# A change to a kernel

A Trainium2 kernel in raw Bass for eight cores. Each change is traced through the code before it is run; then its result is given, and at the end why.

## The inputs

From the reference program:

~~~python
kernel_name = 'mk_macaron_d1_jaxref_1024_85dbb9'
def setup_inputs(seed: int = 0):
    np.random.seed(seed)
    _w = jnp.asarray
    def _L0_attn_setup():
        import jax, jax.numpy as jnp
        import numpy as np
        key = jax.random.key(seed)
        kx, kt = jax.random.split(key)
        b, n, d = (4, 4096, 1024)
        x = jax.random.normal(kx, (b, n, d), dtype=jnp.float32)
        t = jax.random.normal(kt, (n, d), dtype=jnp.float32)
        return {'x': x, 't': t}
    _L0_attn_in = _L0_attn_setup()
    def _L0_ffn_setup():
        import jax, jax.numpy as jnp
        import numpy as np
        DIM = 1024
        HIDDEN = 3072
        SCALE = 1.0 / 127.0
        def _dequant(w_int, dtype):
            return w_int.astype(dtype) * jnp.asarray(SCALE, dtype)
        key = jax.random.key(seed)
        k_x, k_g, k_u, k_d = jax.random.split(key, 4)
        x = jax.random.normal(k_x, (4, 2048, DIM), dtype=jnp.float32)
        w_gate = jax.random.randint(k_g, (HIDDEN, DIM), -127, 128, dtype=jnp.int32)
        w_up = jax.random.randint(k_u, (HIDDEN, DIM), -127, 128, dtype=jnp.int32)
        w_down = jax.random.randint(k_d, (DIM, HIDDEN), -127, 128, dtype=jnp.int32)
        return {'x': x, 'w_gate': w_gate, 'w_up': w_up, 'w_down': w_down}
    _L0_ffn_in = _L0_ffn_setup()
    _d = {
        "L0_attn_x": _L0_attn_in["x"],
        "L0_attn_t": _L0_attn_in["t"],
        "L0_ffn_w_gate": _L0_ffn_in["w_gate"],
        "L0_ffn_w_up": _L0_ffn_in["w_up"],
        "L0_ffn_w_down": _L0_ffn_in["w_down"],
    }
    _x0 = _d["L0_attn_x"]
    _d["L0_attn_x"] = jax.random.normal(jax.random.fold_in(jax.random.key(seed), 1), (8, 8192, 1024), dtype=_x0.dtype)
    del _x0
    return _d
~~~

## The kernel

This version passes the check below. Parts that the changes do not touch are left out, as marked.

~~~python
import contextlib
import math
import numpy as np
import ml_dtypes
import concourse.bass as bass
import concourse.mybir as mybir
from concourse.bass_utils import run_bass_kernel_spmd
F32 = mybir.dt.float32
BF16 = mybir.dt.bfloat16
I32 = mybir.dt.int32
AF = mybir.ActivationFunctionType
ALU = mybir.AluOpType
SEQ, DIM, HID, KLEN = 8192, 1024, 3072, 4096
P = 128
SCALE = float(np.float32(1.0 / 127.0))
EPS = 1e-5
MAGIC = 0x5F3759DF
NTILE = SEQ // P
NBLK = NTILE // 4
NCH = DIM // P
NHT = HID // P
# ... lines 22 to 28 stand in the diff
def _host_constants():
    p = np.arange(P)
    n1p = 2 * (p & 63) + (p >> 6)
    s = np.arange(NS)
# ... lines 33 to 38 stand in the diff
    a = 2 * np.pi * np.outer(n, n) / P
    c_w = np.concatenate([np.cos(a), np.sin(a)], axis=1)
    th = 2 * np.pi * (s[:, None, None] + 0.5) * (n[None, :, None] + 128 * np.arange(64)[None, None, :]) / NFFT
# ... lines 42 to 48 stand in the diff
    def up(self, ins):
        ins.then_inc(self.sem, 1)
        self.n += 1
class Kernel:
    def __init__(self):
# ... lines 54 to 60 stand in the diff
        self.out_h = d("out", [NTILE, P, DIM], F32, kind="ExternalOutput").ap()
        self.s_w = {k: d("s_w" + k, [P, NHT * DIM], BF16, kind="Internal").ap() for k in "gud"}
        self.s_that = d("s_that", [NGRP, P, 2 * NS * P], BF16, kind="Internal").ap()
        self.s_x1 = d("s_x1", [NGRP, P, 64, P], BF16, kind="Internal").ap()
        self.s_win = d("s_win", [NGRP, P, 64, P], BF16, kind="Internal").ap()
        self.s_x2 = d("s_x2", [NTILE, P, DIM], BF16, kind="Internal").ap()
        self.place()
    def at(self, name, cols, dtype, off):
        size = cols * (2 if dtype == BF16 else 4)
        assert off % 64 == 0 and off >= 17408 and off + size <= 229368, (name, off, size)
        return self.nc.alloc_sbuf_tensor_at(name, [P, cols], dtype, offset=off).ap()
    def place(self):
        self.w = {"g": self.at("wg_sb", NHT * DIM, BF16, 17408),
                  "u": self.at("wu_sb", NHT * DIM, BF16, 66560),
                  "d": self.at("wd_sb", NHT * DIM, BF16, 115712)}
        self.hid = self.at("hid", NHT * 512, BF16, 164864)
        self.xb = [self.at("xb0", 4 * DIM, BF16, 203776), self.at("xb1", 4 * DIM, BF16, 189440)]
        self.lnout = [self.at(f"lnout{i}", DIM, BF16, 197632 + 2048 * i) for i in range(3)]
        self.res = [self.at(f"res{i}", 512, F32, 197632 + 2048 * i) for i in range(3)]
        self.ln = self.at("ln", 4 * DIM, BF16, 211968)
        self.xnT = self.at("xnT", NCH * 512, BF16, 220160)
        self.bst = [self.at("bst0", 4 * 12, F32, 228352), self.at("bst1", 4 * 12, F32, 228544)]
        self.mv = [self.at("mv0", 8, F32, 228736), self.at("mv1", 8, F32, 228800)]
# ... lines 84 to 100 stand in the diff
        self.wi = self.at("wi_sb", 2 * P, BF16, 226496)
    def build(self):
        nc = self.nc
        with contextlib.ExitStack() as st:
            self.pair = [st.enter_context(nc.psum_tensor(f"pair{i}", [P, 1024], F32)) for i in range(4)]
            self.pb = [self.pair[i // 2][:, (i % 2) * 512:(i % 2 + 1) * 512] for i in range(8)]
# ... lines 107 to 117 stand in the diff
            self.fs = {}
# ... lines 119 to 132 stand in the diff
                block.vector(self.vector_program)
                block.scalar(self.scalar_program)
                block.gpsimd(self.gpsimd_program)
                block.sync(self.sync_program)
        return nc
    def gpsimd_program(self, g):
# ... lines 139 to 154 stand in the diff
        for i in range(2, NBLK):
            g.wait_ge(s["x1_out"], 64 * (i - 1))
            g.wait_ge(s["l2"], 4 * (i - 1))
            self.load_x(g, i)
        for grp in range(NGRP):
            if grp == 0:
                g.wait_ge(s["x1_out"], 64 * NBLK)
                g.wait_ge(s["down"], 8 * NBLK)
# ... lines 163 to 167 left out
            for q in range(4):
                g.wait_ge(self.c_x2, I2E * grp + 4 * (q + 1))
                g.dma_start(out=self.s_x2.rearrange("j p d -> p j d")[:, 16 * q:16 * q + 16, grp * P:(grp + 1) * P],
                            in_=self.x1[:, 16 * q * P:16 * (q + 1) * P].rearrange("p (j c) -> p j c", j=16)
                            ).then_inc(self.x2_out[q], 16)
    def load_x(self, g, i):
        g.dma_start(out=self.xb[i % 2].rearrange("p (j c) -> p j c", j=4),
                    in_=self.xw[4 * i:4 * i + 4, :, :].rearrange("j p c -> p j c")
                    ).then_inc(self.fs["f1"]["x_in%d" % (i % 2)], 16)
    def cast_weight(self, g, k, q):
        n = NHT * DIM // WCH
# ... lines 179 to 194 stand in the diff
        s = self.fs["f3"]
        for slot in range(3):
            sy.wait_ge(s["o%d" % slot], 16 * ((8 * NBLK - slot + 2) // 3))
    def transposes(self, sy, tag, i):
        s = self.fs[tag]
        xt = self.xnT.rearrange("p (c s) -> p c s", c=NCH)
        if i:
            sy.wait_ge(s["up"], NHT * i)
        for k in range(4):
            sy.wait_ge(s["ln"], 4 * i + k + 1)
            sy.dma_start_transpose(xt[:, :, k * P:(k + 1) * P], self.ln[:, k * DIM:(k + 1) * DIM]
                                   ).then_inc(s["tr"], 16)
    def ffn_sync(self, sy, tag):
        s = self.fs[tag]
        f1 = tag == "f1"
        if not f1:
            sy.wait_ge(self.c_i2, I2E * NGRP)
            self.load_x2(sy, 0)
            self.transposes(sy, tag, 0)
            n = NHT * DIM // WCH
            for q in range(WCH):
                if q == 3:
                    for piece in range(4):
                        sy.wait_ge(self.x2_out[piece], 16 * NGRP)
# ... lines 219 to 221 left out
        for i in range(NBLK):
            if f1 and i:
                self.store_ln2(sy, i - 1)
            if f1 and i == 1:
                n = NHT * DIM // WCH
                for k in "gud":
                    for q in range(WCH):
                        sy.wait_ge(self.w_in[k][q], 16)
                        sy.dma_start(out=self.s_w[k][:, q * n:(q + 1) * n], in_=self.w[k][:, q * n:(q + 1) * n]
                                     ).then_inc(self.w_dump, 16)
            if i + 1 < NBLK:
                self.transposes(sy, tag, i + 1)
            if f1 and i == NBLK - 1:
                sy.wait_ge(s["up"], NHT * NBLK)
# ... lines 236 to 246 stand in the diff
                if not f1:
                    sy.wait_ge(s["ev"], m + 1)
                    sy.dma_start(out=self.out_h[4 * i + k // 2, :, (k % 2) * 512:(k % 2 + 1) * 512],
# ... lines 250 to 257 stand in the diff
                     in_=self.s_x2[4 * i:4 * i + 4, :, :].rearrange("j p d -> p j d")).then_inc(self.fs["f3"]["x_in%d" % (i % 2)], 16)
    def store_ln2(self, sy, i):
        s = self.fs["f1"]
        for k in range(4):
            m = 4 * i + k
            sy.wait_ge(s["l2"], m + 1)
            sy.dma_start(out=self.s_win.rearrange("g p j c -> p j g c")[:, m, :, :],
# ... lines 265 to 289 stand in the diff
        n = NHT * DIM // WCH
        sy.wait_ge(self.c_s2, S2E * NGRP)
# ... lines 292 to 352 stand in the diff
        w_in = self.w_in if f1 else self.w_back
        wg = self.w["g"].rearrange("p (h c q) -> p h c q", h=NHT, c=NCH)
        wu = self.w["u"].rearrange("p (h c q) -> p h c q", h=NHT, c=NCH)
        wd = self.w["d"].rearrange("p (h d) -> p h d", h=NHT)
        xt = self.xnT.rearrange("p (c s) -> p c s", c=NCH)
# ... lines 358 to 370 stand in the diff
            for ht in range(NHT):
                n = i * NHT + ht
                q = ht % 2
                if i == 0 and ht % 6 == 0:
                    t.wait_ge(w_in["g"][ht // 6], 16)
                if n >= 2:
                    t.wait_ge(s["silu"], n - 1)
                for c in range(NCH):
                    ins = t.matmul(pg[q][:, :], wg[:, ht, c, :], xt[:, c, :], start=(c == 0), stop=(c == NCH - 1))
                ins.then_inc(s["gate"], 1)
# ... lines 381 to 384 left out
                for c in range(NCH):
                    ins = t.matmul(pu[q][:, :], wu[:, ht, c, :], xt[:, c, :], start=(c == 0), stop=(c == NCH - 1))
                ins.then_inc(s["up"], 1)
            for k in range(8):
                m = 8 * i + k
                tt, dh = k // 2, k % 2
                if m >= 4:
                    t.wait_ge(s["ev"], m - 3)
                for hc in range(NHT):
                    if i == 0 and k == 0 and hc % 6 == 0:
                        t.wait_ge(w_in["d"][hc // 6], 16)
                    if k == 0 and hc == NHT - 2:
                        t.wait_ge(s["hid"], NHT * (i + 1))
# ... lines 398 to 451 stand in the diff
            pb = self.pb[4 + e % 4]
            if e >= 4:
                t.wait_ge(self.c_x2, I2E * grp + e - 3)
            for jq in range(4):
                for l in (0, 1):
                    n1 = 2 * (4 * e + jq) + l
                    ins = t.matmul(pb[64 * l:64 * l + 64, jq * P:(jq + 1) * P], hv[:, n1, :], zv[0:NR, n1, :],
                                   start=True, stop=True, tile_position=(0, 64 * l))
            ins.then_inc(self.c_i2, 1)
# ... lines 461 to 479 stand in the diff
        for grp in range(NGRP):
# ... lines 481 to 500 stand in the diff
        b = self.bst[which][:, 12 * k:12 * k + 12]
        st.up(v.bn_stats(b[:, 0:6], x[:, k * DIM:k * DIM + 512]))
# ... lines 503 to 513 stand in the diff
        st.up(v.tensor_scalar(y.bitcast(I32), y.bitcast(I32), -1, MAGIC, ALU.mult, ALU.add))
        for _ in range(3):
            v.wait_ge(self.vs, st.n)
            st.up(v.tensor_mul(tmp, y, y))
            v.wait_ge(self.vs, st.n)
            st.up(v.scalar_tensor_tensor(tmp, tmp, -0.5, vv, ALU.mult, ALU.mult))
            v.wait_ge(self.vs, st.n)
            st.up(v.scalar_tensor_tensor(y, tmp, 1.5, y, ALU.add, ALU.mult))
        v.wait_ge(self.vs, st.n)
    def apply(self, v, out, x, which, k):
        return v.tensor_scalar(out, x[:, k * DIM:(k + 1) * DIM], self.mv[which][:, 2 * k:2 * k + 1],
                               self.rs[which][:, k:k + 1], ALU.subtract, ALU.mult)
    def first_norm(self, v, tag, st):
        s = self.fs[tag]
# ... lines 528 to 530 left out
        self.rsqrt(v, st, 0)
        for k in range(4):
            self.apply(v, self.ln[:, k * DIM:(k + 1) * DIM], self.xb[0], 0, k).then_inc(s["ln"], 1)
    def ffn_vector(self, v, tag, st):
        s = self.fs[tag]
        f1 = tag == "f1"
        def ln2(i, k):
            m = 4 * i + k
            if m >= 3:
                v.wait_ge(s["o%d" % (m % 3)], 16 * (m // 3))
            self.apply(v, self.lnout[m % 3][:, :], self.xb[i % 2], 1, k).then_inc(s["l2"], 1)
        for i in range(NBLK):
            xn = self.xb[(i + 1) % 2]
            for ht in range(NHT):
# ... lines 545 to 547 left out
                v.wait_ge(s["up"], n + 1)
                v.tensor_mul(h, h, self.pb[2 + ht % 2][:, :]).then_inc(s["hid"], 1)
                if f1 and i and ht == 0:
                    self.rsqrt(v, st, 1)
                if f1 and i and 1 <= ht <= 4:
                    ln2(i - 1, ht - 1)
                if i + 1 < NBLK:
# ... lines 555 to 558 left out
                    if ht == 18:
                        self.rsqrt(v, st, 0)
                        v.wait_ge(s["tr"], 64 * (i + 1))
                    if 19 <= ht <= 22:
                        k = ht - 19
                        self.apply(v, self.ln[:, k * DIM:(k + 1) * DIM], xn, 0, k).then_inc(s["ln"], 1)
            x = self.xb[i % 2]
            for k in range(8):
                m = 8 * i + k
                xh = x[:, k * 512:(k + 1) * 512]
                v.wait_ge(s["down"], m + 1)
                if f1:
                    v.scalar_tensor_tensor(xh, self.pb[4 + k % 4][:, :], 0.5 * SCALE * SCALE, xh,
                                           ALU.mult, ALU.add).then_inc(s["ev"], 1)
# ... lines 573 to 641 stand in the diff
            s.wait_ge(self.x2_out[q], 16 * NGRP)
        self.ffn_scalar(s, "f3")
    def ffn_scalar(self, sc, tag):
        s = self.fs[tag]
        for n in range(NBLK * NHT):
            ht = n % NHT
# ... lines 648 to 670 stand in the diff
    if "nc" not in _NC:
        _NC["nc"] = Kernel().build()
# ... lines 673 to 683 stand in the diff
    base.update(_host_constants())
    in_maps = []
    for c in range(8):
        m = dict(base)
        m["xw"] = np.ascontiguousarray(tokens(x[c].astype(np.float32), 64).reshape(NTILE, P, DIM))
        in_maps.append(m)
    res = run_bass_kernel_spmd(_NC["nc"], in_maps, core_ids=list(range(8)))
    outs = []
    for c in range(8):
        o = res.results[c]["out"].reshape(64, 2, 64, DIM)
        outs.append(o.transpose(2, 0, 1, 3).reshape(SEQ, DIM))
    return np.stack(outs, axis=0).astype(np.float32)
~~~

## The check

Each version is built for the chip and then run in the instruction-level simulator with its race detector on. The run must end, and the outputs must be finite and agree with the reference within bounds. A version can fail by a data race, a semaphore race, a deadlock, NaN or inf, wrong values, a read of memory that it has not written, or a refusal by the build. The simulator fills memory that was never written with NaN and refuses most reads of bytes that still belong to an earlier tile.

## Change 1, to the kernel above

~~~diff
--- before.py
+++ after.py
@@ -22,7 +22,9 @@
 NGRP = NCH
 NFFT, NS, NR = 12288, 48, 96
 S1E = P // 8
-S2E = NS // 4
+S2E = 12
+NCK = 4
+CKW = 32 * 2 * NS
 I1E = P // 8
 I2E = 16
 WCH = 4
@@ -33,6 +35,7 @@
     n = np.arange(P)
     ang = 2 * np.pi * np.outer(p & 63, s + 0.5) / NR
     c_f = np.concatenate([np.cos(ang), -np.sin(ang)], axis=1)
+    c_t = c_f[64 * (p >> 6) + (p & 31)]
     g = np.exp(-2j * np.pi * (n1p[:, None, None] * (s[None, :, None] + 0.5) / NFFT
                               + n1p[:, None, None] * n[None, None, :] / P))
     c_g = np.stack([g.real, g.imag], axis=2)
@@ -42,7 +45,7 @@
     c_h = np.zeros((P, P, 64))
     c_h[0:NS], c_h[NS:NR] = (2.0 / NFFT) * np.cos(th), (-2.0 / NFFT) * np.sin(th)
     return {k: np.ascontiguousarray(v.reshape(P, -1)).astype(ml_dtypes.bfloat16)
-            for k, v in (("c_f", c_f), ("c_g", c_g), ("c_w", c_w), ("c_h", c_h))}
+            for k, v in (("c_f", c_f), ("c_t", c_t), ("c_g", c_g), ("c_w", c_w), ("c_h", c_h))}
 class Step:
     def __init__(self, sem):
         self.sem, self.n = sem, 0
@@ -54,7 +57,7 @@
         nc = self.nc = bass.Bass("TRN2", target_bir_lowering=False)
         d = nc.dram_tensor
         self.xw = d("xw", [NTILE, P, DIM], F32, kind="ExternalInput").ap()
-        self.tw = d("tw", [NGRP, 2, 32, 64 * P], F32, kind="ExternalInput").ap()
+        self.tw = d("tw", [NGRP, P, 64 * 64], F32, kind="ExternalInput").ap()
         self.w_h = {k: d("w" + k, [P, NHT * DIM], I32, kind="ExternalInput").ap() for k in "gud"}
         self.c_in = {k: d(k, list(v.shape), BF16, kind="ExternalInput").ap()
                      for k, v in _host_constants().items()}
@@ -84,17 +87,17 @@
         self.rs = [self.at("rs0", 4, F32, 228864), self.at("rs1", 4, F32, 228928)]
         self.var = [self.at("var0", 4, F32, 228992), self.at("var1", 4, F32, 229056)]
         self.tmp = [self.at("tmp0", 4, F32, 229120), self.at("tmp1", 4, F32, 229184)]
-        self.tg = self.at("tg_sb", NS * 2 * P, BF16, 115712)
-        self.tf = self.at("tf_sb", NR, BF16, 140288)
-        self.twin = self.at("twin", 64 * P, BF16, 140480)
-        self.tB = self.at("tB", P * 3 * NS, BF16, 156864)
-        self.tX = [self.at(f"tX{i}", 2048, BF16, 193792 + 4096 * i) for i in (0, 1)]
+        self.tg = self.at("tg_sb", NS * 2 * P, BF16, 103424)
+        self.tf = self.at("tf_sb", NR, BF16, 128000)
+        self.twin = self.at("twin", 64 * 64, BF16, 128192)
+        self.tB = self.at("tB", P * 3 * NS, BF16, 136384)
+        self.tX = self.at("tX", P * 2 * NS, BF16, 173248)
         self.g = self.at("g_sb", NS * 2 * P, BF16, 17408)
         self.f = self.at("f_sb", NR, BF16, 41984)
         self.B = self.at("B", P * 3 * NS, BF16, 42176)
         self.win = self.at("win", 64 * P, BF16, 79040)
-        self.T = [self.at(f"T{i}", 2048, BF16, 95424 + 4096 * i) for i in range(3)]
-        self.pq = [self.at("pq0", 2048, BF16, 115904), self.at("pq1", 2048, BF16, 120000)]
+        self.T = [self.at(f"T{i}", CKW, BF16, 95424 + 2 * CKW * i) for i in range(3)]
+        self.q = self.at("q", CKW, BF16, 113856)
         self.Z = self.at("Z", P * P, BF16, 124096)
         self.x1 = self.at("x1", 64 * P, BF16, 156864)
         self.yh = self.at("yh", 3 * NS * P + 64 * P, BF16, 173248)
@@ -107,11 +110,11 @@
             def sem(name):
                 return st.enter_context(nc.semaphore(name))
             self.vs = sem("vec_step")
-            self.tc_in, self.t_in = sem("tc_in"), sem("t_in")
+            self.tc_in, self.tg_in, self.t_in = sem("tc_in"), sem("tg_in"), sem("t_in")
             self.t_s1, self.t_s1v, self.t_s1s = sem("t_s1"), sem("t_s1v"), sem("t_s1s")
             self.t_neg, self.c_neg = sem("t_neg"), sem("c_neg")
             self.t_s2, self.t_s2v, self.t_s2s = sem("t_s2"), sem("t_s2v"), sem("t_s2s")
-            self.th_out = [sem("th_out0"), sem("th_out1")]
+            self.th_out = sem("th_out")
             self.w_in = {k: [sem(f"w{k}_in{q}") for q in range(WCH)] for k in "gud"}
             self.w_back = {k: [sem(f"w{k}_back{q}") for q in range(WCH)] for k in "gud"}
             self.w_dump = sem("w_dump")
@@ -119,14 +122,14 @@
             for t in ("f1", "f3"):
                 self.fs[t] = {k: sem(t + k) for k in (
                     "x_in0", "x_in1", "ln", "tr", "gate", "up", "silu", "hid", "down", "ev",
-                    "o0", "o1", "o2", "x1_out", "l2")}
+                    "o0", "o1", "o2", "x1_out", "l2", "last")}
             self.c_cst, self.c_hw = sem("c_cst"), sem("c_hw")
             self.win_in, self.x1_in = sem("win_in"), sem("x1_in")
             self.x2_out = [sem(f"x2_out{q}") for q in range(4)]
             self.th_in = [sem(f"th_in{i}") for i in range(3)]
-            self.c_s1, self.c_b = sem("c_s1"), sem("c_b")
+            self.c_s1, self.c_bs, self.c_bv = sem("c_s1"), sem("c_bs"), sem("c_bv")
             self.c_s2, self.c_x, self.c_mul = sem("c_s2"), sem("c_x"), sem("c_mul")
-            self.c_i1, self.c_zv, self.c_zs = sem("c_i1"), sem("c_zv"), sem("c_zs")
+            self.c_i1, self.c_z = sem("c_i1"), sem("c_z")
             self.c_i2, self.c_x2 = sem("c_i2"), sem("c_x2")
             with nc.Block() as block:
                 block.tensor(self.tensor_program)
@@ -139,16 +142,16 @@
         s = self.fs["f1"]
         for grp in range(NGRP):
             if grp:
-                g.wait_ge(self.t_s1, S1E * grp)
-            for l in (0, 1):
-                g.dma_start(out=self.twin[64 * l:64 * l + 32, :], in_=self.tw[grp, l, :, :]).then_inc(self.t_in, 16)
+                g.wait_ge(self.t_s1, 8 * grp)
+            g.dma_start(out=self.twin[:, :], in_=self.tw[grp, :, :]).then_inc(self.t_in, 16)
             if grp == 0:
                 self.load_x(g, 0)
             if grp < WCH:
                 self.cast_weight(g, "g", grp)
-                self.cast_weight(g, "u", grp)
-        for half in (0, 1):
-            g.wait_ge(self.th_out[half], 16 * 3 * NGRP)
+                if grp < WCH - 1:
+                    self.cast_weight(g, "u", grp)
+        g.wait_ge(self.th_out, 16 * NGRP)
+        self.cast_weight(g, "u", WCH - 1)
         self.load_x(g, 1)
         for q in range(WCH):
             self.cast_weight(g, "d", q)
@@ -179,16 +182,14 @@
         g.dma_start(out=self.w[k][:, q * n:(q + 1) * n], in_=self.w_h[k][:, q * n:(q + 1) * n]
                     ).then_inc(self.w_in[k][q], 16)
     def sync_program(self, sy):
-        sy.dma_start(out=self.tg[:, :], in_=self.c_in["c_g"][:, :]).then_inc(self.tc_in, 16)
-        sy.dma_start(out=self.tf[:, :], in_=self.c_in["c_f"][:, :]).then_inc(self.tc_in, 16)
-        for grp in range(NGRP):
-            for ck in range(6):
-                sy.wait_ge(self.t_s2v, 6 * grp + ck + 1)
-                sy.wait_ge(self.t_s2s, 6 * grp + ck + 1)
-                sy.dma_start(out=self.s_that[grp, :, ck * 2048:(ck + 1) * 2048], in_=self.tX[ck % 2][:, :]
-                             ).then_inc(self.th_out[ck % 2], 16)
-            if grp == 0:
+        sy.dma_start(out=self.tf[:, :], in_=self.c_in["c_t"][:, :]).then_inc(self.tc_in, 16)
+        sy.dma_start(out=self.tg[:, :], in_=self.c_in["c_g"][:, :]).then_inc(self.tg_in, 16)
+        for grp in range(NGRP):
+            if grp == 1:
                 self.transposes(sy, "f1", 0)
+            sy.wait_ge(self.t_s2v, S2E // 2 * (grp + 1))
+            sy.wait_ge(self.t_s2s, S2E // 2 * (grp + 1))
+            sy.dma_start(out=self.s_that[grp, :, :], in_=self.tX[:, :]).then_inc(self.th_out, 16)
         self.ffn_sync(sy, "f1")
         self.conv_sync(sy)
         self.ffn_sync(sy, "f3")
@@ -236,11 +237,20 @@
                 sy.wait_ge(self.w_dump, 16 * 3 * WCH)
                 sy.dma_start(out=self.g[:, :], in_=self.c_in["c_g"][:, :]).then_inc(self.c_cst, 16)
                 sy.dma_start(out=self.f[:, :], in_=self.c_in["c_f"][:, :]).then_inc(self.c_cst, 16)
+                for slot in range(3):
+                    sy.wait_ge(s["o%d" % slot], 16 * ((4 * (NBLK - 1) - slot + 2) // 3))
+                sy.dma_start(out=self.win[:, 0:60 * P], in_=self.s_win[0, :, 0:60, :].rearrange("p j c -> p (j c)")
+                             ).then_inc(self.win_in, 16)
             for k in range(8):
                 m = 8 * i + k
                 if f1 and k % 2 == 1:
                     j = 4 * i + k // 2
                     sy.wait_ge(s["ev"], m + 1)
+                    if i == NBLK - 1:
+                        sy.wait_ge(s["l2"], j + 1)
+                        sy.dma_start(out=self.s_win.rearrange("g p j c -> p j g c")[:, j, :, :],
+                                     in_=self.ln[:, (k // 2) * DIM:(k // 2 + 1) * DIM].rearrange(
+                                         "p (g c) -> p g c", g=NGRP)).then_inc(s["last"], 16)
                     sy.dma_start(out=self.s_x1.rearrange("g p j c -> p j g c")[:, j, :, :],
                                  in_=self.xb[i % 2][:, (k // 2) * DIM:(k // 2 + 1) * DIM].rearrange(
                                      "p (g c) -> p g c", g=NGRP)).then_inc(s["x1_out"], 16)
@@ -250,8 +260,6 @@
                                  in_=self.res[m % 3][:, :]).then_inc(s["o%d" % (m % 3)], 16)
             if not f1 and i + 2 < NBLK:
                 self.load_x2(sy, i + 2)
-        if f1:
-            self.store_ln2(sy, NBLK - 1)
     def load_x2(self, sy, i):
         sy.wait_ge(self.x2_out[i // 4], 16 * NGRP)
         sy.dma_start(out=self.xb[i % 2].rearrange("p (j d) -> p j d", j=4),
@@ -265,25 +273,23 @@
                          in_=self.lnout[m % 3].rearrange("p (g c) -> p g c", g=NGRP)).then_inc(s["o%d" % (m % 3)], 16)
     def conv_sync(self, sy):
         s = self.fs["f1"]
-        for slot in range(3):
-            sy.wait_ge(s["o%d" % slot], 16 * ((4 * NBLK - slot + 2) // 3))
-        self.load_win(sy, 0)
+        sy.wait_ge(s["last"], 64)
+        sy.dma_start(out=self.win[:, 60 * P:], in_=self.s_win[0, :, 60:64, :].rearrange("p j c -> p (j c)")
+                     ).then_inc(self.win_in, 16)
         sy.wait_ge(s["down"], 8 * NBLK)
         sy.wait_ge(s["tr"], 64 * NBLK)
-        for ck in range(3):
-            self.load_that(sy, 0, ck)
+        for n in range(3):
+            self.load_that(sy, n)
         sy.dma_start(out=self.yh[:, 3 * NS * P:], in_=self.c_in["c_h"][:, :]).then_inc(self.c_hw, 16)
         sy.dma_start(out=self.wi[:, :], in_=self.c_in["c_w"][:, :]).then_inc(self.c_hw, 16)
         sy.wait_ge(self.c_s1, S1E)
         self.load_win(sy, 1)
         for grp in range(NGRP):
-            for ck in range(3, 6):
-                sy.wait_ge(self.c_mul, 6 * grp + ck - 2)
-                self.load_that(sy, grp, ck)
-            if grp + 1 < NGRP:
-                for ck in range(3):
-                    sy.wait_ge(self.c_mul, 6 * grp + ck + 4)
-                    self.load_that(sy, grp + 1, ck)
+            for ck in range(NCK):
+                n = NCK * grp + ck
+                if n + 3 < NCK * NGRP:
+                    sy.wait_ge(self.c_mul, n + 1)
+                    self.load_that(sy, n + 3)
             if grp + 2 < NGRP:
                 sy.wait_ge(self.c_s1, S1E * (grp + 2))
                 self.load_win(sy, grp + 2)
@@ -292,61 +298,68 @@
         for q in range(WCH):
             sy.dma_start(out=self.w["g"][:, q * n:(q + 1) * n], in_=self.s_w["g"][:, q * n:(q + 1) * n]
                          ).then_inc(self.w_back["g"][q], 16)
-        sy.wait_ge(self.c_mul, 6 * NGRP)
+        sy.wait_ge(self.c_mul, NCK * NGRP)
         for q in range(WCH):
             sy.dma_start(out=self.w["u"][:, q * n:(q + 1) * n], in_=self.s_w["u"][:, q * n:(q + 1) * n]
                          ).then_inc(self.w_back["u"][q], 16)
     def load_win(self, sy, grp):
         sy.dma_start(out=self.win[:, :], in_=self.s_win[grp, :, :, :].rearrange("p j c -> p (j c)")
                      ).then_inc(self.win_in, 16)
-    def load_that(self, sy, grp, ck):
-        sy.dma_start(out=self.T[ck % 3][:, :], in_=self.s_that[grp, :, ck * 2048:(ck + 1) * 2048]
-                     ).then_inc(self.th_in[ck % 3], 16)
+    def load_that(self, sy, n):
+        grp, ck = n // NCK, NCK - 1 - n % NCK
+        sy.dma_start(out=self.T[n % 3][:, :], in_=self.s_that[grp, :, ck * CKW:(ck + 1) * CKW]
+                     ).then_inc(self.th_in[n % 3], 16)
     def tensor_program(self, t):
-        t.wait_ge(self.tc_in, 32)
+        t.wait_ge(self.tc_in, 16)
         for grp in range(NGRP):
             self.t_group_tensor(t, grp)
         self.ffn_tensor(t, "f1")
         t.wait_ge(self.c_cst, 32)
-        self.s1_tensor(t, 0)
+        for e in range(S1E):
+            self.s1_unit(t, 0, e)
         t.wait_ge(self.c_hw, 32)
         for grp in range(NGRP):
             self.s2_tensor(t, grp)
-            if grp + 1 < NGRP:
-                self.s1_tensor(t, grp + 1)
-            self.inverse_tensor(t, grp)
+            for e in range(I1E):
+                self.i1_unit(t, grp, e)
+                if grp + 1 < NGRP:
+                    self.s1_unit(t, grp + 1, e)
+            self.i2_tensor(t, grp)
         self.ffn_tensor(t, "f3")
     def t_group_tensor(self, t, grp):
         winv = self.twin.rearrange("p (j c) -> p j c", j=64)
         Bv = self.tB.rearrange("p (a k c) -> p a k c", a=3, c=P)
         gv = self.tg.rearrange("p (s a q) -> p s a q", s=NS, a=2)
-        t.wait_ge(self.t_in, 32 * (grp + 1))
-        for e in range(S1E):
-            pb = self.pair[2 + e % 2]
-            u = S1E * grp + e
+        t.wait_ge(self.t_in, 16 * (grp + 1))
+        for u in range(8):
+            half = [self.pair[2 * (u % 2)], self.pair[2 * (u % 2) + 1]]
             if u >= 2:
-                t.wait_ge(self.t_s1s if e % 2 == 0 else self.t_s1v, (u - 2) // 2 + 1)
-            for c in range(8 * e, 8 * e + 8):
-                o = (c % 8 // 4) * 512 + c % 4 * NR
-                for l in (0, 1):
-                    ins = t.matmul(pb[64 * l:64 * l + 64, o:o + NR], winv[64 * l:64 * l + 32, :, c],
-                                   self.tf[64 * l:64 * l + 32, :], start=True, stop=True,
-                                   tile_position=(64 * l, 64 * l))
+                t.wait_ge(self.t_s1s, 8 * grp + u - 1)
+                t.wait_ge(self.t_s1v, 8 * grp + u - 1)
+            elif grp:
+                t.wait_ge(self.t_s2s, S2E // 2 * (grp - 1) + 5 + u)
+                t.wait_ge(self.t_s2v, S2E // 2 * (grp - 1) + 5 + u)
+            for c in range(8):
+                o = (c // 4) * 512 + c % 4 * NR
+                for h in (0, 1):
+                    for l in (0, 1):
+                        r = 64 * l + 32 * h
+                        ins = t.matmul(half[h][64 * l:64 * l + 64, o:o + NR], winv[r:r + 32, :, 8 * u + c],
+                                       self.tf[r:r + 32, :], start=True, stop=True, tile_position=(r, 64 * l))
             ins.then_inc(self.t_s1, 1)
+        if grp == 0:
+            t.wait_ge(self.tg_in, 16)
         for e in range(S2E):
-            u = S2E * grp + e
             if e in (0, 3):
                 t.wait_ge(self.t_neg, 2 * grp + (1 if e == 0 else 2))
-            if u >= 2:
-                t.wait_ge(self.t_s2s if e % 2 == 0 else self.t_s2v, (u - 2) // 2 + 1)
-            self.s2_matmuls(t, self.pair[e % 2], gv, Bv, e).then_inc(self.t_s2, 1)
-    def s2_matmuls(self, t, pb, gv, Bv, e):
-        for sq in range(4):
-            k = 4 * e + sq
-            o = pb[:, 256 * sq:256 * sq + 256]
-            t.matmul(o, gv[:, k, 0, :], Bv[:, 1:3, k, :], start=True, stop=False)
-            ins = t.matmul(o, gv[:, k, 1, :], Bv[:, 0:2, k, :], start=False, stop=True)
-        return ins
+            if e >= 4:
+                t.wait_ge(self.t_s2s if e % 2 == 0 else self.t_s2v, S2E // 2 * grp + (e - 4) // 2 + 1)
+            for sq in range(4):
+                k = 4 * e + sq
+                o = self.pair[e % 4][:, 256 * sq:256 * sq + 256]
+                t.matmul(o, gv[:, k, 0, :], Bv[:, 1:3, k, :], start=True, stop=False)
+                ins = t.matmul(o, gv[:, k, 1, :], Bv[:, 0:2, k, :], start=False, stop=True)
+            ins.then_inc(self.t_s2, 1)
     def ffn_tensor(self, t, tag):
         s = self.fs[tag]
         f1 = tag == "f1"
@@ -358,13 +371,10 @@
         hid = self.hid.rearrange("p (h s) -> p h s", h=NHT)
         pg, pu, pd = self.pb[0:2], self.pb[2:4], self.pb[4:8]
         if f1:
-            t.wait_ge(self.t_s1s, S1E // 2 * NGRP)
-            t.wait_ge(self.t_s1v, S1E // 2 * NGRP)
             t.wait_ge(self.t_s2s, S2E // 2 * NGRP)
             t.wait_ge(self.t_s2v, S2E // 2 * NGRP)
         else:
-            t.wait_ge(self.c_zs, 12 * NGRP)
-            t.wait_ge(self.c_zv, 4 * NGRP)
+            t.wait_ge(self.c_z, I1E * NGRP)
             t.wait_ge(self.c_x2, I2E * NGRP)
         for i in range(NBLK):
             t.wait_ge(s["tr"], 64 * (i + 1))
@@ -398,54 +408,65 @@
                     ins = t.matmul(pd[k % 4][:, :], hid[:, hc, tt * P:(tt + 1) * P],
                                    wd[:, hc, dh * 512:(dh + 1) * 512], start=(hc == 0), stop=(hc == NHT - 1))
                 ins.then_inc(s["down"], 1)
-    def s1_tensor(self, t, grp):
+    def s1_unit(self, t, grp, e):
         winv = self.win.rearrange("p (j c) -> p j c", j=64)
-        t.wait_ge(self.win_in, 16 * (grp + 1))
-        if grp == 0:
-            t.wait_ge(self.fs["f1"]["ev"], 8 * NBLK)
-        if grp >= 2:
-            t.wait_ge(self.c_x2, I2E * (grp - 1))
-        for e in range(S1E):
-            pb = self.pair[2 + e % 2]
-            if e >= 2:
-                t.wait_ge(self.c_b, S1E * grp + e - 1)
-            for c in range(8 * e, 8 * e + 8):
-                o = (c % 8 // 4) * 512 + c % 4 * NR
-                for l in (0, 1):
-                    ins = t.matmul(pb[64 * l:64 * l + 64, o:o + NR], winv[64 * l:64 * l + 64, :, c],
-                                   self.f[64 * l:64 * l + 64, :], start=True, stop=True,
-                                   tile_position=(64 * l, 64 * l))
-            ins.then_inc(self.c_s1, 1)
+        if e == 0:
+            t.wait_ge(self.win_in, 16 * (grp + 2))
+            if grp == 0:
+                t.wait_ge(self.fs["f1"]["ev"], 8 * NBLK)
+            else:
+                t.wait_ge(self.c_x2, I2E * (grp - 1))
+        pb = self.pair[2 + e % 2]
+        if e >= 2:
+            self.wait_b(t, grp, e - 2)
+        for c in range(8 * e, 8 * e + 8):
+            o = (c % 8 // 4) * 512 + c % 4 * NR
+            for l in (0, 1):
+                ins = t.matmul(pb[64 * l:64 * l + 64, o:o + NR], winv[64 * l:64 * l + 64, :, c],
+                               self.f[64 * l:64 * l + 64, :], start=True, stop=True,
+                               tile_position=(64 * l, 64 * l))
+        ins.then_inc(self.c_s1, 1)
+    def wait_b(self, eng, grp, e):
+        if e < 10:
+            eng.wait_ge(self.c_bs, 10 * grp + e + 1)
+        else:
+            eng.wait_ge(self.c_bv, 6 * grp + e - 9)
     def s2_tensor(self, t, grp):
         Bv = self.B.rearrange("p (a k c) -> p a k c", a=3, c=P)
         gv = self.g.rearrange("p (s a q) -> p s a q", s=NS, a=2)
         for e in range(S2E):
-            if e in (0, 3):
+            if e in (0, 1):
                 t.wait_ge(self.c_neg, 2 * grp + (1 if e == 0 else 2))
             if e >= 2:
                 t.wait_ge(self.c_x, S2E * grp + e - 1)
-            self.s2_matmuls(t, self.pair[e % 2], gv, Bv, e).then_inc(self.c_s2, 1)
-    def inverse_tensor(self, t, grp):
+            c0 = 64 * (1 - e // 6)
+            for sq in range(8):
+                k = 8 * (e % 6) + sq
+                o = self.pair[e % 2][:, 128 * sq:128 * sq + 128]
+                t.matmul(o, gv[:, k, 0, :], Bv[:, 1:3, k, c0:c0 + 64], start=True, stop=False)
+                ins = t.matmul(o, gv[:, k, 1, :], Bv[:, 0:2, k, c0:c0 + 64], start=False, stop=True)
+            ins.then_inc(self.c_s2, 1)
+    def i1_unit(self, t, grp, e):
+        pb = self.pair[e % 2]
+        if e % 4 == 0:
+            t.wait_ge(self.c_mul, NCK * grp + e // 4 + 1)
+        if e < 2:
+            t.wait_ge(self.c_x, S2E * (grp + 1))
+        else:
+            t.wait_ge(self.c_z, I1E * grp + e - 1)
+        for cq in range(8):
+            a = 3 * NS * (8 * (I1E - 1 - e) + cq)
+            o = pb[:, cq * P:(cq + 1) * P]
+            t.matmul(o, self.yh[:, a + NS:a + NS + P], self.wi[:, 0:P], start=True, stop=False)
+            ins = t.matmul(o, self.yh[:, a:a + P], self.wi[:, P:2 * P], start=False, stop=True)
+        ins.then_inc(self.c_i1, 1)
+    def i2_tensor(self, t, grp):
         hv = self.yh[0:NR, 3 * NS * P:].rearrange("p (n q) -> p n q", n=P)
         zv = self.Z.rearrange("p (n c) -> p n c", c=P)
-        t.wait_ge(self.c_mul, 6 * (grp + 1))
-        for e in range(I1E):
-            pb = self.pair[e % 2]
-            if e >= 2:
-                if (e - 2) % 4 == 3:
-                    t.wait_ge(self.c_zv, 4 * grp + (e - 1) // 4)
-                else:
-                    t.wait_ge(self.c_zs, 12 * grp + (e - 1) - (e - 1) // 4)
-            for cq in range(8):
-                c = 8 * e + cq
-                o = pb[:, cq * P:(cq + 1) * P]
-                t.matmul(o, self.yh[:, 3 * NS * c + NS:3 * NS * c + NS + P], self.wi[:, 0:P], start=True, stop=False)
-                ins = t.matmul(o, self.yh[:, 3 * NS * c:3 * NS * c + P], self.wi[:, P:2 * P], start=False, stop=True)
-            ins.then_inc(self.c_i1, 1)
-        t.wait_ge(self.c_zs, 12 * (grp + 1))
-        t.wait_ge(self.c_zv, 4 * (grp + 1))
+        t.wait_ge(self.c_z, I1E * (grp + 1))
         if grp + 1 < NGRP:
-            t.wait_ge(self.c_b, S1E * (grp + 2))
+            self.wait_b(t, grp + 1, S1E - 2)
+            self.wait_b(t, grp + 1, S1E - 1)
         else:
             t.wait_ge(self.c_x2, I2E * grp)
         for e in range(I2E):
@@ -461,19 +482,17 @@
     def vector_program(self, v):
         st = Step(self.vs)
         for grp in range(NGRP):
-            for e in range(1, S1E, 2):
-                v.wait_ge(self.t_s1, S1E * grp + e + 1)
-                self.s1_copy(v.tensor_copy, self.tB, e).then_inc(self.t_s1v, 1)
-            v.wait_ge(self.t_s1v, S1E // 2 * (grp + 1))
-            v.wait_ge(self.t_s1s, S1E // 2 * (grp + 1))
+            for u in range(8):
+                v.wait_ge(self.t_s1, 8 * grp + u + 1)
+                self.s1_copy(v.tensor_copy, self.tB, 8 + u, self.pair[2 * (u % 2) + 1]).then_inc(self.t_s1v, 1)
+            v.wait_ge(self.t_s1v, 8 * (grp + 1))
+            v.wait_ge(self.t_s1s, 8 * (grp + 1))
             self.negate(v, self.tB, self.t_neg)
+            if grp:
+                v.wait_ge(self.th_out, 16 * grp)
             for e in range(1, S2E, 2):
-                ck = e // 2
-                u = 3 * grp + ck // 2
                 v.wait_ge(self.t_s2, S2E * grp + e + 1)
-                if u:
-                    v.wait_ge(self.th_out[ck % 2], 16 * u)
-                self.s2_copy(v.tensor_copy, self.tx_slots(e), e).then_inc(self.t_s2v, 1)
+                self.tx_copy(v.tensor_copy, e).then_inc(self.t_s2v, 1)
             if grp == 0:
                 self.first_norm(v, "f1", st)
         self.ffn_vector(v, "f1", st)
@@ -481,20 +500,18 @@
             self.conv_vector(v, grp, st)
         self.first_norm(v, "f3", st)
         self.ffn_vector(v, "f3", st)
-    def s1_copy(self, copy, B, e):
+    def s1_copy(self, copy, B, e, pb):
         return copy(B[:, NS * P:].rearrange("p (k b c) -> p k b c", k=NR, c=4)[:, :, 2 * e:2 * e + 2, :],
-                    self.pair[2 + e % 2].rearrange("p (b w) -> p b w", b=2)[:, :, 0:4 * NR].rearrange(
-                        "p b (c k) -> p k b c", c=4))
+                    pb.rearrange("p (b w) -> p b w", b=2)[:, :, 0:4 * NR].rearrange("p b (c k) -> p k b c", c=4))
     def negate(self, v, B, sem):
         for a, b in ((0, 12 * P), (12 * P, NS * P)):
             v.tensor_scalar(B[:, a:b], B[:, 2 * NS * P + a:2 * NS * P + b], -1.0, None, ALU.mult).then_inc(sem, 1)
     def i1_copy(self, copy, e):
         return copy(self.Z[0:NR, :].rearrange("p (n c) -> p n c", c=P)[:, :, 8 * e:8 * e + 8],
                     self.pair[e % 2][0:NR, :].rearrange("p (c n) -> p n c", c=8))
-    def s2_copy(self, copy, out, e):
-        return copy(out, self.pair[e % 2].rearrange("p (s r c) -> p c r s", s=4, r=2))
-    def tx_slots(self, e):
-        return self.tX[e // 2 % 2].rearrange("p (c r s) -> p c r s", c=P, r=2)[:, :, :, 4 * (e % 2):4 * (e % 2) + 4]
+    def tx_copy(self, copy, e):
+        tv = self.tX.rearrange("p (c r s) -> p c r s", c=P, r=2)
+        return copy(tv[:, :, :, 4 * e:4 * e + 4], self.pair[e % 4].rearrange("p (s r c) -> p c r s", s=4, r=2))
     def planes(self):
         return self.yh[:, 0:3 * NS * P].rearrange("p (c a s) -> p c a s", c=P, a=3)
     def tile_stats(self, v, st, x, which, k):
@@ -503,11 +520,11 @@
         st.up(v.bn_stats(b[:, 6:12], x[:, k * DIM + 512:(k + 1) * DIM]))
         v.wait_ge(self.vs, st.n)
         st.up(v.bn_aggr(self.mv[which][:, 2 * k:2 * k + 2], b))
-    def rsqrt(self, v, st, which):
-        mv = self.mv[which].rearrange("p (k two) -> p k two", two=2)
-        vv, y, tmp = self.var[which], self.rs[which], self.tmp[which]
+    def rsqrt(self, v, st, which, k0=0, k1=4):
+        mv = self.mv[which].rearrange("p (k two) -> p k two", two=2)[:, k0:k1, :]
+        vv, y, tmp = (t[:, k0:k1] for t in (self.var[which], self.rs[which], self.tmp[which]))
         v.wait_ge(self.vs, st.n)
-        st.up(v.tensor_scalar(vv[:, :], mv[:, :, 1], 1.0, EPS, ALU.mult, ALU.add))
+        st.up(v.tensor_scalar(vv, mv[:, :, 1], 1.0, EPS, ALU.mult, ALU.add))
         v.wait_ge(self.vs, st.n)
         st.up(v.tensor_single_scalar(y.bitcast(I32), vv.bitcast(I32), 1, ALU.logical_shift_right))
         v.wait_ge(self.vs, st.n)
@@ -573,69 +590,70 @@
                     if k % 2 == 1:
                         v.wait_ge(s["ev"], m + 1)
                         self.tile_stats(v, st, x, 1, k // 2)
+                        if i == NBLK - 1:
+                            tt = k // 2
+                            self.rsqrt(v, st, 1, tt, tt + 1)
+                            self.apply(v, self.ln[:, tt * DIM:(tt + 1) * DIM], x, 1, tt).then_inc(s["l2"], 1)
                 else:
                     if m >= 3:
                         v.wait_ge(s["o%d" % (m % 3)], 16 * (m // 3))
                     v.scalar_tensor_tensor(self.res[m % 3][:, :], self.pb[4 + k % 4][:, :], 0.5 * SCALE * SCALE, xh,
                                            ALU.mult, ALU.add).then_inc(s["ev"], 1)
-        if f1:
-            self.rsqrt(v, st, 1)
-            for k in range(4):
-                ln2(NBLK - 1, k)
     def conv_vector(self, v, grp, st):
+        yv = self.planes()
+        Q = self.q.rearrange("p (c r s) -> p c r s", c=32, r=2)
         if grp == 0:
             v.wait_ge(self.fs["f1"]["x1_out"], 64 * NBLK)
             v.wait_ge(self.fs["f1"]["down"], 8 * NBLK)
-            for slot in range(3):
-                v.wait_ge(self.fs["f1"]["o%d" % slot], 16 * ((4 * NBLK - slot + 2) // 3))
-            v.wait_ge(self.c_b, S1E)
-            self.negate(v, self.B, self.c_neg)
-        Pt, Qt = (t.rearrange("p (c r s) -> p c r s", c=P, r=2) for t in self.pq)
-        yv = self.planes()
-        for ck in range(6):
-            n = 6 * grp + ck
-            sl = slice(8 * ck, 8 * ck + 8)
-            X = yv[:, :, 1:3, sl]
-            T = self.T[ck % 3].rearrange("p (c r s) -> p c r s", c=P, r=2)
-            v.wait_ge(self.c_x, S2E * grp + 2 * (ck + 1))
-            v.wait_ge(self.th_in[ck % 3], 16 * (2 * grp + ck // 3 + 1))
+            v.wait_ge(self.fs["f1"]["last"], 64)
+            self.last_units(v, 0)
+        for ck in range(NCK):
+            n = NCK * grp + ck
+            cs = slice(32 * (NCK - 1 - ck), 32 * (NCK - ck))
+            T = self.T[n % 3].rearrange("p (c r s) -> p c r s", c=32, r=2)
+            if ck % 2 == 0:
+                v.wait_ge(self.c_x, S2E * grp + 6 * (ck // 2 + 1))
+            v.wait_ge(self.th_in[n % 3], 16 * (n // 3 + 1))
             if n:
                 v.wait_ge(self.c_mul, n)
-            v.tensor_mul(Pt, X, T)
-            v.tensor_mul(Qt[:, :, 0, :], X[:, :, 0, :], T[:, :, 1, :])
-            st.up(v.tensor_mul(Qt[:, :, 1, :], X[:, :, 1, :], T[:, :, 0, :]))
+            v.tensor_mul(Q[:, :, 0, :], yv[:, cs, 1, :], T[:, :, 1, :])
+            st.up(v.tensor_mul(Q[:, :, 1, :], yv[:, cs, 2, :], T[:, :, 0, :]))
             v.wait_ge(self.vs, st.n)
-            v.tensor_sub(yv[:, :, 1, sl], Pt[:, :, 0, :], Pt[:, :, 1, :])
-            st.up(v.tensor_add(yv[:, :, 2, sl], Qt[:, :, 0, :], Qt[:, :, 1, :]))
+            st.up(v.tensor_mul(T, yv[:, cs, 1:3, :], T))
             v.wait_ge(self.vs, st.n)
-            v.tensor_scalar(yv[:, :, 0, sl], yv[:, :, 2, sl], -1.0, None, ALU.mult).then_inc(self.c_mul, 1)
+            v.tensor_sub(yv[:, cs, 1, :], T[:, :, 0, :], T[:, :, 1, :])
+            st.up(v.tensor_add(yv[:, cs, 2, :], Q[:, :, 0, :], Q[:, :, 1, :]))
+            v.wait_ge(self.vs, st.n)
+            v.tensor_scalar(yv[:, cs, 0, :], yv[:, cs, 2, :], -1.0, None, ALU.mult).then_inc(self.c_mul, 1)
         if grp + 1 < NGRP:
-            v.wait_ge(self.c_b, S1E * (grp + 2))
-            self.negate(v, self.B, self.c_neg)
-        for e in range(3, I1E, 4):
-            v.wait_ge(self.c_i1, I1E * grp + e + 1)
-            self.i1_copy(v.tensor_copy, e).then_inc(self.c_zv, 1)
+            self.last_units(v, grp + 1)
         v.wait_ge(self.x1_in, 16 * (grp + 1))
         for e in range(I2E):
             v.wait_ge(self.c_i2, I2E * grp + e + 1)
             xs = self.x1[:, e * 512:(e + 1) * 512]
             v.tensor_add(xs, xs, self.pb[4 + e % 4][:, :]).then_inc(self.c_x2, 1)
+    def last_units(self, v, grp):
+        for e in range(10, S1E):
+            v.wait_ge(self.c_s1, S1E * grp + e + 1)
+            self.s1_copy(v.tensor_copy, self.B, e, self.pair[2 + e % 2]).then_inc(self.c_bv, 1)
+        v.wait_ge(self.c_bv, 6 * (grp + 1))
+        v.wait_ge(self.c_bs, 10 * (grp + 1))
+        self.negate(v, self.B, self.c_neg)
     def scalar_program(self, s):
         for grp in range(NGRP):
-            for e in range(0, S1E, 2):
-                s.wait_ge(self.t_s1, S1E * grp + e + 1)
-                self.s1_copy(s.copy, self.tB, e).then_inc(self.t_s1s, 1)
+            for u in range(8):
+                s.wait_ge(self.t_s1, 8 * grp + u + 1)
+                self.s1_copy(s.copy, self.tB, u, self.pair[2 * (u % 2)]).then_inc(self.t_s1s, 1)
+            if grp:
+                s.wait_ge(self.th_out, 16 * grp)
             for e in range(0, S2E, 2):
-                ck = e // 2
-                u = 3 * grp + ck // 2
                 s.wait_ge(self.t_s2, S2E * grp + e + 1)
-                if u:
-                    s.wait_ge(self.th_out[ck % 2], 16 * u)
-                self.s2_copy(s.copy, self.tx_slots(e), e).then_inc(self.t_s2s, 1)
-        for half in (0, 1):
-            s.wait_ge(self.th_out[half], 16 * 3 * NGRP)
+                self.tx_copy(s.copy, e).then_inc(self.t_s2s, 1)
+        s.wait_ge(self.th_out, 16 * NGRP)
         self.ffn_scalar(s, "f1")
-        self.s1_scalar(s, 0)
+        s.wait_ge(self.w_dump, 16 * 3 * WCH)
+        for e in range(10):
+            self.s1_unit_scalar(s, 0, e)
         for grp in range(NGRP):
             self.conv_scalar(s, grp)
         for q in range(4):
@@ -648,23 +666,23 @@
             sc.wait_ge(s["gate"], n + 1)
             sc.activation(self.hid[:, ht * 512:(ht + 1) * 512], self.pb[ht % 2][:, :], AF.Silu, scale=SCALE
                           ).then_inc(s["silu"], 1)
-    def s1_scalar(self, s, grp):
-        if grp == 0:
-            s.wait_ge(self.w_dump, 16 * 3 * WCH)
-        for e in range(S1E):
-            s.wait_ge(self.c_s1, S1E * grp + e + 1)
-            self.s1_copy(s.copy, self.B, e).then_inc(self.c_b, 1)
+    def s1_unit_scalar(self, s, grp, e):
+        s.wait_ge(self.c_s1, S1E * grp + e + 1)
+        self.s1_copy(s.copy, self.B, e, self.pair[2 + e % 2]).then_inc(self.c_bs, 1)
     def conv_scalar(self, s, grp):
         yv = self.planes()
         for e in range(S2E):
+            c0, k0 = 64 * (1 - e // 6), 8 * (e % 6)
             s.wait_ge(self.c_s2, S2E * grp + e + 1)
-            self.s2_copy(s.copy, yv[:, :, 1:3, 4 * e:4 * e + 4], e).then_inc(self.c_x, 1)
-        if grp + 1 < NGRP:
-            self.s1_scalar(s, grp + 1)
+            s.copy(yv[:, c0:c0 + 64, 1:3, k0:k0 + 8],
+                   self.pair[e % 2].rearrange("p (s r c) -> p c r s", s=8, r=2)).then_inc(self.c_x, 1)
         for e in range(I1E):
-            if e % 4 != 3:
-                s.wait_ge(self.c_i1, I1E * grp + e + 1)
-                self.i1_copy(s.copy, e).then_inc(self.c_zs, 1)
+            s.wait_ge(self.c_i1, I1E * grp + e + 1)
+            z = I1E - 1 - e
+            s.copy(self.Z[0:NR, :].rearrange("p (n c) -> p n c", c=P)[:, :, 8 * z:8 * z + 8],
+                   self.pair[e % 2][0:NR, :].rearrange("p (c n) -> p n c", c=8)).then_inc(self.c_z, 1)
+            if grp + 1 < NGRP and e < 10:
+                self.s1_unit_scalar(s, grp + 1, e)
 _NC = {}
 def kernel(L0_attn_x, L0_attn_t, L0_ffn_w_gate, L0_ffn_w_up, L0_ffn_w_down):
     x = np.asarray(L0_attn_x)
@@ -673,11 +691,11 @@
     def tokens(a, n2):
         return a.reshape(n2, 64, 2, DIM).transpose(1, 2, 0, 3)
     t = tokens(np.asarray(L0_attn_t, dtype=np.float32), 32)
-    t = t.reshape(64, 2, 32, NGRP, P).transpose(3, 1, 2, 0, 4)
+    t = t.reshape(64, 2, 32, NGRP, 2, 64).transpose(3, 1, 4, 2, 0, 5)
     wt = [np.asarray(w, dtype=np.int32).reshape(NHT, P, NCH, P).transpose(3, 0, 2, 1)
           for w in (L0_ffn_w_gate, L0_ffn_w_up)]
     wd = np.asarray(L0_ffn_w_down, dtype=np.int32).reshape(DIM, NHT, P).transpose(2, 1, 0)
-    base = {"tw": np.ascontiguousarray(t.reshape(NGRP, 2, 32, 64 * P)),
+    base = {"tw": np.ascontiguousarray(t.reshape(NGRP, P, 64 * 64)),
             "wg": np.ascontiguousarray(wt[0].reshape(P, -1)),
             "wu": np.ascontiguousarray(wt[1].reshape(P, -1)),
             "wd": np.ascontiguousarray(wd.reshape(P, -1))}
~~~

### Trace

1. Hunks in order.
- Constants: `S2E = 12`, `NCK = 4`, `CKW = 3072`; new table `c_t`; `tw` becomes [NGRP, 128, 4096].
- Placement: `tg/tf/twin/tB` move, one `tX`, `T` slots of `CKW`, one `q`.
- Semaphores: `tg_in`, single `th_out`, `last`, `c_bs`, `c_bv`, `c_z`.
- gpsimd: one `twin` load per group; u piece 3 after `th_out`.
- sync: one `s_that` store per group; early `win` load of tiles 0..59; last four LN tiles stored from `ln`.
- conv_sync: `T` by column chunk, descending.
- tensor: t stage 1 in 32-row tiles; s1 interleaved with i1; s2 by column halves.
- vector and scalar: copies re-divided to match.
- Host: new `tw` transposition.

2. Placement in bytes. `tg` is 103424..128000, `tf` ..128192, `twin` ..136384, `tB` ..173248, `tX` ..197824. Weight u piece 3 is 103424..115712, over `tg`; it and the d pieces follow `g.wait_ge(self.th_out, 16 * NGRP)`, and the last store follows every stage 2 matmul. u pieces 0 to 2 stop at 103424. `tX` runs over `hid`, `xb1` and 192 bytes of `lnout0`; scalar and `load_x(g, 1)` wait for `th_out`, and `lnout` is written only after silu. `T` is 95424..113856, `q` ..120000, `Z` from 124096. Offsets divide by 64.

3. Does the t layout match? Host axes become grp, l, h, n2, n1, c, so partition 64l+32h+n2. `c_t` takes row 64(p>>6)+(p&31), and `c_f` depends on p&63, so n2 is right. Column 8u+c of half h is channel 64h+8u+c; scalar copies to `u`, vector to `8 + u`. These agree.

4. Row tiles in t stage 1. Positions r = 0, 32, 64, 96 with output partitions 64l. The Trainium skill (TensorE: Matmul & The Clock Gate) allows starts 0/32/64/96 matching operand partitions, and the PSUM page forbids different row tiles in one bank × quadrant together. h=0 and h=1 share quadrants but write `half[0]` and `half[1]`, different pairs; l=0 and l=1 share a bank but not quadrants. Each bank × quadrant gets one row tile within a unit.

5. PSUM reuse in the t phase. u=0 writes pairs 0,1; u=1 writes 2,3; u>=2 waits both copies to u-1. Stage 2 uses pair e%4: e=8 is scalar's 5th copy, e=9 vector's 5th, e=10 and 11 the 6th. The next group's `6*(grp-1)+5+u` asks 5 for pairs 0,1 and 6 for 2,3, exact. Stage 2 e=0..3 sit behind `t_neg`, after `t_s1v` and `t_s1s` reach 8*(grp+1). For e=4 the wait is scalar copy 1 (e=0); for e=11, vector copy 4 (e=7). `tX` writes for grp wait `th_out` 16*grp.

6. Can sync stall at the transposes in grp 1? Store 0 is issued first; vector then runs `first_norm`, which needs `x_in0`, loaded in gpsimd's grp 0. No cycle. `tg_in` is waited before the first read of `tg`.

7. Last f1 block. Vector writes `ln` tile tt after `down` m+1; the tensor queue waited `tr` 64*16 before that block's gates, so the last transpose has read `ln`. The column slices in `rsqrt` keep every `st.n` wait, and `tile_stats` ends in `bn_aggr` counted by `st`. `l2` is 60 after the block 14 tiles, and j=60 waits 61. The `last` stores total 64.

8. Early `win`. Slot waits: (60-slot+2)//3 = 20 each, and blocks 0..14 give 20 stores per slot. `win` lies in weight u, behind `up` and `w_dump`. Two loads bring `win_in` to 32, asked as 16*(0+2); group 1 asks 48. Load 1 waits `c_s1` 16. Agrees.

9. Does the removal of vector's `o` waits free `lnout` too early? Sync waited all 60 before issuing any `last` store, and vector waits `last` 64 before `c_neg`; `c_neg` gates s2 and hence scalar's writes to `yh`. `c_h` covers `ln`, and sync itself waits `last` first. For `c_h` over the tail of `xb0`, the last block uses `xb1`; block 14's stores on the same sync queue read it earlier, and that overlap and its waits are unaltered by the diff.

10. s1/i1 interleave. wait_b: e<10 asks `c_bs` 10grp+e+1; e=10 asks `c_bv` 6grp+1. Units 12 and later of grp+1 wait for vector's `last_units`, which follows four products of grp. Those need `c_x` 12 and T chunks up to 4grp+3; sync issues chunk n+3 after `c_mul` n+1, and by then i1 e=12 already needed `c_mul` 4. Vector's `c_s1` e=10 and e=11 need copies 8 and 9 from scalar, which do not wait on vector beyond i1. No cycle appears. Sync's wait for `c_s1` 16*(grp+2) comes after chunk 4grp+6 is issued.

11. B and PSUM there. Scalar starts B copies of grp+1 after its copies of all s2 units; vector's come after `c_s1`, later in PE order. s1 unit 0 of grp+1 waits `c_x2` 16*grp, clearing pairs 2,3 of i2(grp-1). Before s1 e=0 and 1, the copies of e=14 and 15 were covered by `c_neg`. i2 waits copies 14 and 15. i1 e<2 waits all `c_x`; s2 e<2 follows i2, which waited `c_z`.

12. Column order. s2 e=0..5 make columns 64..127; `c_neg` 2 at e=1 covers k=8..15. Chunk ck=0 is columns 96..127 and T chunk 3; i1 e=0..3 are c 127..96. The stationary slice `a + NS : a + NS + P` reads 32 elements past column c, into plane 0 of c+1. Is that written? Descending order makes c+1 done: c=95 reads 96 from the earlier chunk, and c=127 reads `c_h`, waited by `c_hw` 32. Closed.

13. Product. Q reads T and X first; after `st.n`, T is overwritten in place by X*T on identical addresses; then sub and add, then the negated plane with `c_mul`. T slot n%3 is reloaded after `c_mul` n+1. Slot 0 at n=3 asks 32. Shapes are [128,32,2,48] throughout.

14. Return to f3. g reload waits all `c_s2`; u reload waits final `c_mul`, covering `T` and the start of `q`; d follows `c_i2`. Tensor waits `c_z` 128 and `c_x2`. The d reload lines are left out.

15. Weighing: no access was found open. The riskiest is the i1 read past column c into plane 0 of c+1, closed by `8 * (I1E - 1 - e) + cq` with `c_mul` per four units. What remains is builder acceptance of 32-row tiles at row 96 with 64 columns, which the skill's start list supports. Forecast: the version passes.

Verdict before the run: it passes the check (chance of passing: 80 in 100).

### Result

The version passed the check.

## Why change 1 passed

A near version failed with a data race:

~~~text
RaceCondition: Single-core race (core 0)
READ(B_74) without proper synchronization with prior op WRITE(B_74) which is DVE instruction #1580, but this READ is only synchronized with DVE instructions through #1579.
Prior Instruction I-33936 : DVE TensorScalarPtr out=[dt.bfloat16@B_74_set+1536:[[18432, 128], [1, 4608]]] in=[dt.bfloat16@B_74_set+13824:[[18432, 128], [1, 4608]], -1] op0=AluOpType.mult reverse0=False op1=AluOpType.bypass reverse1=False apply_transpose=False is_tensor_scalar_addr=False is_scalar_tensor_tensor=False is_tensor_tensor_scan=False negate_second_output=False  update:S[c_neg]++1
[cut]
~~~

From that version to this one:

~~~diff
--- before.py
+++ after.py
@@ -307,5 +307,5 @@
                      ).then_inc(self.win_in, 16)
     def load_that(self, sy, n):
-        grp, ck = n // NCK, n % NCK
+        grp, ck = n // NCK, NCK - 1 - n % NCK
         sy.dma_start(out=self.T[n % 3][:, :], in_=self.s_that[grp, :, ck * CKW:(ck + 1) * CKW]
                      ).then_inc(self.th_in[n % 3], 16)
@@ -436,9 +436,9 @@
         gv = self.g.rearrange("p (s a q) -> p s a q", s=NS, a=2)
         for e in range(S2E):
-            if e in (0, 2):
+            if e in (0, 1):
                 t.wait_ge(self.c_neg, 2 * grp + (1 if e == 0 else 2))
             if e >= 2:
                 t.wait_ge(self.c_x, S2E * grp + e - 1)
-            c0 = 64 * (e // 6)
+            c0 = 64 * (1 - e // 6)
             for sq in range(8):
                 k = 8 * (e % 6) + sq
@@ -456,5 +456,5 @@
             t.wait_ge(self.c_z, I1E * grp + e - 1)
         for cq in range(8):
-            a = 3 * NS * (8 * e + cq)
+            a = 3 * NS * (8 * (I1E - 1 - e) + cq)
             o = pb[:, cq * P:(cq + 1) * P]
             t.matmul(o, self.yh[:, a + NS:a + NS + P], self.wi[:, 0:P], start=True, stop=False)
@@ -610,5 +610,5 @@
         for ck in range(NCK):
             n = NCK * grp + ck
-            cs = slice(32 * ck, 32 * ck + 32)
+            cs = slice(32 * (NCK - 1 - ck), 32 * (NCK - ck))
             T = self.T[n % 3].rearrange("p (c r s) -> p c r s", c=32, r=2)
             if ck % 2 == 0:
@@ -673,5 +673,5 @@
         yv = self.planes()
         for e in range(S2E):
-            c0, k0 = 64 * (e // 6), 8 * (e % 6)
+            c0, k0 = 64 * (1 - e // 6), 8 * (e % 6)
             s.wait_ge(self.c_s2, S2E * grp + e + 1)
             s.copy(yv[:, c0:c0 + 64, 1:3, k0:k0 + 8],
@@ -679,5 +679,6 @@
         for e in range(I1E):
             s.wait_ge(self.c_i1, I1E * grp + e + 1)
-            s.copy(self.Z[0:NR, :].rearrange("p (n c) -> p n c", c=P)[:, :, 8 * e:8 * e + 8],
+            z = I1E - 1 - e
+            s.copy(self.Z[0:NR, :].rearrange("p (n c) -> p n c", c=P)[:, :, 8 * z:8 * z + 8],
                    self.pair[e % 2][0:NR, :].rearrange("p (c n) -> p n c", c=8)).then_inc(self.c_z, 1)
             if grp + 1 < NGRP and e < 10:
~~~

Stage 2 of the convolution now takes eight k rows per unit, `k = 8 * (e % 6) + sq`. `negate` fills plane 0 in two writes split at `12 * P`: k 0 to 11, then k 12 to 47, each raising `c_neg`. Unit e=0 reads k 0 to 7 and needs only the first. Unit e=1 reads k 8 to 15 through `Bv[:, 0:2, k, c0:c0 + 64]`, so k 12 to 15 come from the second write. `if e in (0, 1):` makes e=1 wait for `2 * grp + 2`, which closes this.

The near version had `if e in (0, 2):`, so e=1 ran with only the first increment awaited. Its message names that second write: `B_74_set+1536` is 12·128, 4608 is 36·128, the update is `S[c_neg]++1`, and the READ is ordered only through #1579, one short of #1580. The reading instruction is cut away, but the printed code leaves only e=1: e=0 reads no k past 7, and every later unit follows the wait at e=2. That a read needs proper synchronization with the prior write is the message's rule; the split comes from the code.

The descending column order is separate. With ascending columns, a chunk's last column reads 32 elements into the next column's plane 0 before that chunk is multiplied. The near version had that order too, but its printed message reports the `c_neg` race, so no run shown isolates this fault.

On a chip. No chip run of this version is shown, and a pass in the simulator leaves that open.

The trace in hindsight. Step 12 decided it, with "`c_neg` 2 at e=1 covers k=8..15", but it did not state the split at k=12 that makes the wait necessary, and step 15 ranked the `i1` overrun as the riskiest access instead.

Step 13 is false in "Shapes are [128,32,2,48] throughout": only `v.tensor_mul(T, yv[:, cs, 1:3, :], T)` has that shape; the two `Q` products, the sub, the add and the negated plane are [128,32,48].

Step 9 closed the `c_h` write over the tail of `xb0` by issue order on the sync queue and by being unaltered; the pass settles it for the simulator only. Its "its waits are unaltered by the diff" is not right: in `conv_sync` the `o` waits ahead of that load became `sy.wait_ge(s["last"], 64)`. Step 14 rested on left-out lines for the d reload. The pass also settles builder acceptance of the tiles at row 96.

To carry over. When a change enlarges the rows each matmul unit reads from a buffer filled in several signalled writes, recompute which unit first crosses each write's boundary and check that its wait names that write's count.
